# A change to a kernel

A Trainium2 kernel in Tile for eight cores. Each change is traced through the code before it is run; then its result is given, and at the end why.

## The inputs

From the reference program:

~~~python
kernel_name = 'mk_seq_postln_d1_jaxref_r8_1ad984'
~~~

The reference program's inputs, by name, type and shape, before any split over the cores:

~~~text
L0_attn_x: bfloat16 [8, 512, 256]
L0_attn_Wq: bfloat16 [256, 256]
L0_attn_Wk: bfloat16 [64, 256]
L0_attn_Wv: bfloat16 [64, 256]
L0_attn_Wo: bfloat16 [256, 256]
L0_ffn_w_gate: bfloat16 [256, 1024]
L0_ffn_w_up: bfloat16 [256, 1024]
L0_ffn_w_down: bfloat16 [1024, 256]
~~~

## The kernel

This version passes the check below.

~~~python
import numpy as np
import ml_dtypes
import concourse.bass as bass
import concourse.tile as tile
from concourse import mybir
BF = mybir.dt.bfloat16
F32 = mybir.dt.float32
A = mybir.AluOpType
F = mybir.ActivationFunctionType
SCALE = 8.0 ** -0.5
EPS = 1e-5
S, D, H, G = 512, 256, 32, 8
SETS = [(0, 0), (0, 1), (0, 2), (1, 0), (1, 1), (1, 2), (2, 0), (2, 1)]
BLOCKS = [(0, 128), (128, 128), (256, 128), (384, 64), (448, 64)]
def input_shard_spec():
    return {"L0_attn_x": (("core_a", "core_b", "hbm"), None, None)}
def _consts():
    ident = np.eye(128, dtype=np.float32)
    pq = np.zeros((128, 256), np.float32)
    for i in range(3):
        for r in range(4):
            for d in range(8):
                rho, col = 32 * i + 8 * r + d, 32 * r + 8 * i + d
                pq[rho, col] = 1.0
                e, sgn = (d - 4, 1.0) if d >= 4 else (d + 4, -1.0)
                pq[32 * i + 8 * r + e, 128 + col] = sgn
    pkv = np.zeros((128, 192), np.float32)
    for g in range(G):
        for d in range(8):
            c = 8 * g + d
            pkv[c, c] = 1.0
            e, sgn = (d - 4, 1.0) if d >= 4 else (d + 4, -1.0)
            pkv[8 * g + e, 64 + c] = sgn
            pkv[64 + c, 128 + c] = 1.0
    sel = np.zeros((128, 8, 128), np.float32)
    ones = np.zeros((128, 24), np.float32)
    par_of = (np.arange(128) // 32) % 2
    ones[:, 16] = par_of == 0
    ones[:, 17] = par_of == 1
    for s, (t, i) in enumerate(SETS):
        for r in range(4):
            for d in range(8):
                sel[8 * s + d, s, 32 * r + 8 * i + d] = 1.0
                sel[64 + 8 * s + d, s, 32 * r + 8 * i + d] = 1.0
            ones[32 * r + 24 + i, 2 * s + r % 2] = 1.0
            ones[32 * r + 27 + i, 2 * s + r % 2] = 1.0
    inv = 1.0 / 10000.0 ** (np.arange(0, 8, 2, dtype=np.float32) / 8)
    fr = np.einsum("i,j->ij", np.arange(S, dtype=np.float32), inv.astype(np.float32))
    emb = np.concatenate([fr, fr], -1)
    cos = np.tile(np.cos(emb).T, (16, 1))
    sin = np.tile(np.sin(emb).T, (16, 1))
    kcs = np.concatenate([cos[:64], sin[64:]], 0)
    return ident, pq, pkv, ones, cos, sin, kcs, sel
def kernel(tc, ins, outs):
    nc = tc.nc
    out = outs[0]
    x = ins["L0_attn_x"]
    ident, pq, pkv, ones, cos, sin, kcs, sel = _consts()
    bf = ml_dtypes.bfloat16
    cat = lambda *ps: np.ascontiguousarray(np.concatenate(ps, 1))
    c_a = nc.inline_tensor(cat(ident, pkv).astype(bf), name="c_a")
    c_b = nc.inline_tensor(cat(kcs).astype(bf), name="c_b")
    c_c = nc.inline_tensor(cat(pq, cos[:, :128], sin[:, :128], sel[:, 0, :]).astype(bf), name="c_c")
    c_d = nc.inline_tensor(cat(cos[:, 128:], sin[:, 128:]).astype(bf), name="c_d")
    c_e = nc.inline_tensor(np.ascontiguousarray(sel[:, 1:].reshape(128, 896)).astype(bf), name="c_e")
    c_f = nc.inline_tensor(np.ascontiguousarray(ones), name="c_f")
    import contextlib
    with contextlib.ExitStack() as es:
        cp = es.enter_context(tc.tile_pool(name="const", bufs=1))
        wp = es.enter_context(tc.tile_pool(name="work", bufs=2))
        pp = es.enter_context(tc.tile_pool(name="probs", bufs=4))
        psS = es.enter_context(tc.tile_pool(name="psS", bufs=2, space=bass.MemoryType.PSUM))
        psM = es.enter_context(tc.tile_pool(name="psM", bufs=4, space=bass.MemoryType.PSUM))
        ms = contextlib.ExitStack()
        ms.enter_context(tc.manual_schedule(engines={mybir.EngineType.PE, mybir.EngineType.Activation, mybir.EngineType.DVE, mybir.EngineType.Pool}))
        ca = cp.tile([128, 320], BF, name="ca")
        kcst = cp.tile([128, S], BF, name="kcst")
        cc_ = cp.tile([128, 640], BF, name="cc_")
        trig = cp.tile([128, 2, 384], BF, name="trig")
        selt = cp.tile([128, 7, 128], BF, name="selt")
        onesf = cp.tile([128, 24], F32, name="onesf")
        xs = cp.tile([128, 4, D], BF, name="xs")
        wq = cp.tile([96, 3, D], BF, name="wq")
        wkv = cp.tile([128, D], BF, name="wkv")
        wo = cp.tile([128, 2, D], BF, name="wo")
        wg = cp.tile([128, 2, 1024], BF, name="wg")
        wu = cp.tile([128, 2, 1024], BF, name="wu")
        wd = cp.tile([128, 2, 4, D], BF, name="wd")
        xv = x[0, :, :].rearrange("(t p) d -> p t d", p=128)
        nc.scalar.dma_start(out=ca[:], in_=c_a[:, :])
        nc.sync.dma_start(out=wkv[:64, :], in_=ins["L0_attn_Wk"][:, :])
        nc.sync.dma_start(out=wkv[64:, :], in_=ins["L0_attn_Wv"][:, :])
        nc.scalar.dma_start(out=xs[:, 0:2, :], in_=xv[:, 0:2, :])
        nc.sync.dma_start(out=xs[:, 2:4, :], in_=xv[:, 2:4, :])
        nc.scalar.dma_start(out=kcst[:], in_=c_b[:, :])
        nc.sync.dma_start(out=wq[:, 0:2, :], in_=ins["L0_attn_Wq"][0:192, :].rearrange("(t p) d -> p t d", p=96))
        nc.sync.dma_start(out=cc_[:], in_=c_c[:, :])
        nc.sync.dma_start(out=onesf[:], in_=c_f[:, :])
        nc.sync.dma_start(out=wq[:64, 2, :], in_=ins["L0_attn_Wq"][192:256, :])
        nc.sync.dma_start(out=selt[:], in_=c_e[:, :].rearrange("p (a s) -> p a s", a=7))
        nc.sync.dma_start(out=trig[:], in_=c_d[:, :].rearrange("p (a s) -> p a s", a=2))
        nc.sync.dma_start(out=wo[:], in_=ins["L0_attn_Wo"][:, :].rearrange("(t p) d -> p t d", p=128))
        nc.sync.dma_start(out=wg[:], in_=ins["L0_ffn_w_gate"][:, :].rearrange("(t p) i -> p t i", p=128))
        nc.sync.dma_start(out=wu[:], in_=ins["L0_ffn_w_up"][:, :].rearrange("(t p) i -> p t i", p=128))
        nc.sync.dma_start(out=wd[:], in_=ins["L0_ffn_w_down"][:, :].rearrange("(h j r) n -> j h r n", h=2, r=4))
        idt = ca[:, 0:128]
        pkvt = ca[:, 128:320]
        pqt = cc_[:, 0:256]
        trig0 = cc_[:, 256:512].rearrange("p (a s) -> p a s", a=2)
        sel0 = cc_[:, 512:640]
        zero = cp.tile([128, 512], BF, name="zero")
        nc.vector.memset(zero[:], 0.0)
        mhalf = cp.tile([128, 1], F32, name="mhalf")
        nc.gpsimd.memset(mhalf[:], -0.5)
        id2 = cp.tile([128, 128], BF, name="id2")
        nc.gpsimd.tensor_scalar(id2[:], idt, 2.0, None, op0=A.mult)
        xT = cp.tile([128, 2, S], BF, name="xT")
        wqT = cp.tile([128, 3, 2, 256], BF, name="wqT")
        wkvT = cp.tile([128, 2, 192], BF, name="wkvT")
        woT = cp.tile([128, 2, D], BF, name="woT")
        QT = cp.tile([128, 3, S], BF, name="QT")
        KR = cp.tile([128, S], BF, name="KR")
        KF = cp.tile([128, 8, S], BF, name="KF")
        KP = [[cp.tile([128, S], BF, name="KP%d_%d" % (i, j)) for j in range(2)] for i in range(8)]
        V = cp.tile([128, 4, G, 9], BF, name="V")
        nc.gpsimd.memset(V[:, :, :, 8:9], 1.0)
        work = [0.0]
        def mm(o_, l_, r_, start, stop):
            nc.tensor.matmul(o_, l_, r_, start=start, stop=stop)
            n = 1
            for k in r_.shape[1:]:
                n *= k
            work[0] += n * l_.shape[0] / 128.0
        def tr(o_, i_, id_):
            nc.tensor.transpose(o_, i_, id_)
            work[0] += i_.shape[1] * i_.shape[0] / 128.0
        def warm(dst, n):
            nc.tensor.matmul(dst, zero[:, 0:128], zero[:, 0:n], start=True, stop=True)
            work[0] += n
        du = psM.tile([128, 512], F32, name="du", tag="om")
        for _ in range(6):
            warm(du[:], 512)
        pkw = psM.tile([128, 2, 192], F32, name="pkw", tag="om")
        for kt in range(2):
            mm(pkw[:, kt, :], wkv[:, kt * 128:(kt + 1) * 128], pkvt, True, True)
        nc.vector.tensor_copy(wkvT[:], pkw[:])
        pt = [psM.tile([128, 2, 256], BF, name="ptx", tag="om") for _ in range(2)]
        for hf in range(2):
            for tt in range(2):
                for kt in range(2):
                    tr(pt[hf][:, kt, tt * 128:(tt + 1) * 128], xs[:, 2 * hf + tt, kt * 128:(kt + 1) * 128], idt)
        nc.vector.tensor_copy(xT[:, :, 0:256], pt[0][:])
        nc.scalar.copy(xT[:, :, 256:512], pt[1][:])
        scA = psS.tile([128, 1024], F32, name="sc", tag="sc")
        scB = psS.tile([128, 1024], F32, name="sc", tag="sc")
        def wq_t(t, dst):
            n = 96 if t < 2 else 64
            for kt in range(2):
                mm(dst[:, kt * 256:(kt + 1) * 256], wq[:n, t, kt * 128:(kt + 1) * 128], pqt[:n, :], True, True)
        def q_mm(t, c0, cn, da, dr):
            for o_, lo in ((da, 0), (dr, 128)):
                for kt in range(2):
                    mm(o_, wqT[:, t, kt, lo:lo + 128], xT[:, kt, c0:c0 + cn], kt == 0, kt == 1)
        def q_rope(dst, pa, pr, shape, cos_, sin_):
            ta = wp.tile([128, 384], BF, name="ta")
            tb = wp.tile([128, 384], BF, name="tb")
            n = 1
            for k in shape:
                n *= k
            va, vb = ta[:, 0:n], tb[:, 0:n]
            if len(shape) == 2:
                va, vb = (v.rearrange("p (t q) -> p t q", t=shape[0]) for v in (va, vb))
            nc.vector.tensor_tensor(va, pa, cos_, op=A.mult)
            nc.vector.tensor_tensor(vb, pr, sin_, op=A.mult)
            nc.vector.tensor_tensor(dst, va, vb, op=A.add)
        pka = psM.tile([128, 512], F32, name="pka", tag="om")
        for hf in range(2):
            for kt in range(2):
                mm(pka[:, hf * 256:(hf + 1) * 256], wkvT[:, kt, 0:128], xT[:, kt, hf * 256:(hf + 1) * 256], kt == 0, kt == 1)
        for hf in range(2):
            cs = slice(hf * 256, (hf + 1) * 256)
            nc.vector.tensor_tensor(KR[:, cs], pka[:, cs], kcst[:, cs], op=A.mult)
        wq_t(0, scA[:, 0:512])
        nc.scalar.copy(wqT[:, 0].rearrange("p k c -> p (k c)"), scA[:, 0:512])
        wq_t(1, scA[:, 512:1024])
        nc.scalar.copy(wqT[:, 1].rearrange("p k c -> p (k c)"), scA[:, 512:1024])
        pk = psM.tile([128, 512], F32, name="pk", tag="om")
        mm(pk[:], sel0, KR[:], True, True)
        q_mm(0, 0, 128, scB[:, 0:128], scB[:, 128:256])
        wq_t(2, scB[:, 512:1024])
        nc.scalar.activation(KP[0][0][:], pk[:], F.Identity, scale=onesf[:, 16:17], bias=onesf[:, 0:1])
        q_rope(QT[:, 0, 0:128], scB[:, 0:128], scB[:, 128:256], (128,), trig0[:, 0, :], trig0[:, 1, :])
        nc.scalar.copy(wqT[:, 2].rearrange("p k c -> p (k c)"), scB[:, 512:1024])
        nc.vector.tensor_scalar(KP[0][1][:], pk[:], onesf[:, 17:18], onesf[:, 1:2], op0=A.mult, op1=A.add)
        def setup_rest():
            def kp_set(s, tag, engs):
                pk = psM.tile([128, 512], F32, name="pk", tag="om")
                mm(pk[:], selt[:, s - 1, :], KR[:], True, True)
                nc.vector.tensor_copy(KF[:, s, :], pk[:])
                for par in range(2):
                    engs[par].tensor_scalar(KP[s][par][:], KF[:, s, :], onesf[:, 16 + par:17 + par], onesf[:, 2 * s + par:2 * s + par + 1], op0=A.mult, op1=A.add)
            kp_set(1, "u", (nc.vector, nc.vector))
            pv = psM.tile([128, 4, 64], F32, name="pv", tag="om")
            for kt in range(4):
                for k2 in range(2):
                    mm(pv[:, kt, :], xT[:, k2, kt * 128:(kt + 1) * 128], wkvT[:, k2, 128:192], k2 == 0, k2 == 1)
            nc.vector.tensor_copy(V[:, :, :, 0:8], pv[:].rearrange("p k (g d) -> p k g d", g=G))
            yield
            kp_set(2, "om", (nc.vector, nc.gpsimd))
            yield
            kp_set(3, "om", (nc.gpsimd, nc.gpsimd))
            yield
            pa = psM.tile([128, 2, 128], F32, name="pa", tag="om")
            pr = psM.tile([128, 2, 128], F32, name="pr", tag="om")
            for t in (1, 2):
                q_mm(t, 0, 128, pa[:, t - 1, :], pr[:, t - 1, :])
            q_rope(QT[:, 1:3, 0:128], pa[:], pr[:], (2, 128), *(trig0[:, k:k + 1, :].to_broadcast([128, 2, 128]) for k in range(2)))
            yield
            tag = ["g", "u"]
            for step in (4, 5, "q0", 6, "q1", 7, "q2"):
                if isinstance(step, int):
                    kp_set(step, "om", (nc.gpsimd, nc.gpsimd))
                else:
                    t = int(step[1])
                    pa = psM.tile([128, 384], F32, name="pa", tag="om")
                    pr = psM.tile([128, 384], F32, name="pr", tag="om")
                    for o_, lo in ((pa, 0), (pr, 128)):
                        for kt in range(2):
                            mm(o_[:], wqT[:, t, kt, lo:lo + 128], xT[:, kt, 128:512], kt == 0, kt == 1)
                        if lo == 0:
                            yield
                    q_rope(QT[:, t, 128:512], pa[:], pr[:], (384,), trig[:, 0, :], trig[:, 1, :])
                yield
            woP = cp.tile([128, 2, 2, 128], BF, name="woP")
            for ot in range(2):
                nc.gpsimd.tensor_copy(woP[:, ot].rearrange("p j (h d) -> p j h d", d=8), wo[:, ot, :].rearrange("p (h j d) -> p j h d", j=2, d=8))
            yield
            pt = psM.tile([128, 2, D], BF, name="pto", tag="om")
            for kt in range(2):
                for ot in range(2):
                    tr(pt[:, kt, ot * 128:(ot + 1) * 128], woP[:, ot, kt, :], idt)
            nc.vector.tensor_copy(woT[:], pt[:])
        def scores_exp(b0, bn, heads, pad):
            sc = psS.tile([128, 1024], F32, name="sc", tag="sc")
            if pad > 0:
                warm(sc[:, 0:pad], pad)
            scv = sc[:].rearrange("p (b k j q) -> p b k j q", b=2, k=4, q=bn)
            for kt in range(4):
                for j in range(len(heads) // 2):
                    for b in range(2):
                        s, r = divmod(heads[j], 4)
                        p = 64 * b
                        mm(scv[:, b, kt, j, :], KP[s][r][p:p + 64, kt * 128:(kt + 1) * 128],
                           QT[p:p + 64, SETS[s][0], b0:b0 + bn], True, True)
            pr = pp.tile([128, 1024], BF, name="pr")
            nc.scalar.activation(pr[:], sc[:], F.Exp, scale=SCALE)
            return pr[:].rearrange("p (b k n) -> p b k n", b=2, k=4)
        def av(o, pr, heads, bn):
            for b in range(2):
                h = heads[0] + 2 * b
                for kt in range(4):
                    mm(o[:, h if bn == 128 else h // 2, :], pr[:, b, kt, :], V[:, kt, h // 4, :], kt == 0, kt == 3)
        def layernorm(dst, y, bn, eps):
            st = wp.tile([128, 6], F32, name="st")
            mv = wp.tile([128, 2], F32, name="mv")
            ve = wp.tile([128, 1], F32, name="ve")
            rs = wp.tile([128, 1], F32, name="rs")
            nc.vector.bn_stats(st[:bn, :], y)
            nc.vector.bn_aggr(mv[:bn, :], st[:bn, :])
            nc.vector.tensor_scalar(ve[:bn, :], mv[:bn, 1:2], eps, None, op0=A.add)
            nc.gpsimd.tensor_tensor(rs[:bn, :], ve[:bn, :], mhalf[:bn, :], op=A.pow)
            nc.vector.tensor_scalar(dst, y, mv[:bn, 0:1], rs[:bn, :], op0=A.subtract, op1=A.mult)
        ffn_done = [0]
        tail = [False]
        def post(bi, o):
            b0, bn = BLOCKS[bi]
            last = bi == len(BLOCKS) - 1
            def gap(n=1):
                for _ in range(n):
                    yield
            nh = H if bn == 128 else H // 2
            rd = wp.tile([128, H], F32, name="rd")
            on = wp.tile([128, 256], BF, name="on")
            nc.vector.reciprocal(rd[:, :nh], o[:, :, 8])
            if bn == 128:
                onv = on[:].rearrange("p (j h d) -> p h j d", j=2, d=8)
                ov = o[:].rearrange("p (h j) e -> p h j e", j=2)[:, :, :, 0:8]
                rv = rd[:].rearrange("p (h j) -> p h j", j=2).unsqueeze(3).to_broadcast([128, 16, 2, 8])
            else:
                onv = on[:, 0:128].rearrange("p (h d) -> p h d", d=8)
                ov = o[:, :, 0:8]
                rv = rd[:, :nh].unsqueeze(2).to_broadcast([128, nh, 8])
            nc.vector.tensor_tensor(onv, ov, rv, op=A.mult)
            yield from gap(3 if bn == 128 else 2)
            pt = psM.tile([128, 2, 128], BF, name="pt2", tag="om")
            if bn == 128:
                for j in range(2):
                    tr(pt[:, j, :], on[:, j * 128:(j + 1) * 128], idt)
            else:
                tr(pt[:, :, 0:64], on[:, 0:128], idt)
            oT = wp.tile([128, 2, 128], BF, name="oT")
            nc.vector.tensor_copy(oT[:, :, :bn], pt[:, :, :bn])
            yield from gap()
            pw = psM.tile([128, D], F32, name="pwo", tag="om")
            for kt in range(2):
                mm(pw[:bn, kt * 128:(kt + 1) * 128], xT[:, kt, b0:b0 + bn], idt, kt == 0, False)
            for kt in range(2):
                mm(pw[:bn, :], oT[:, kt, :bn], woT[:, kt, :], False, kt == 1)
            x1 = wp.tile([128, D], BF, name="x1", bufs=3)
            layernorm(x1[:bn, :], pw[:bn, :], bn, EPS)
            yield from gap(3)
            pt = psM.tile([128, 2, 128], BF, name="pt3", tag="om")
            for kt in range(2):
                tr(pt[:, kt, :bn], x1[:bn, kt * 128:(kt + 1) * 128], idt[:bn, :bn])
            x1T = wp.tile([128, 2, 128], BF, name="x1T")
            nc.vector.tensor_copy(x1T[:, :, :bn], pt[:, :, :bn])
            yield from gap()
            hs = []
            def up_half(pool_tile, w, hf, r0):
                for r in (r0, r0 + 1):
                    for kt in range(2):
                        mm(pool_tile[:, r, :bn], w[:, kt, bass.ds(hf * 512 + r, 128, step=4)], x1T[:, kt, :bn], kt == 0, kt == 1)
            while ffn_done[0] < bi:
                yield
            for hf in range(2):
                if last:
                    gu = psS.tile([128, 2, 4, 128], F32, name="gu", tag="sc")
                    pg, pu = gu[:, 0], gu[:, 1]
                else:
                    pg = psM.tile([128, 4, 128], F32, name="pg", tag="om")
                up_half(pg, wg, hf, 0)
                yield from gap()
                up_half(pg, wg, hf, 2)
                yield from gap()
                th = wp.tile([128, 4, 128], F32, name="th")
                silu = tail[0]
                if silu:
                    nc.scalar.activation(th[:, :, :bn], pg[:, :, :bn], F.Silu)
                else:
                    nc.scalar.activation(th[:, :, :bn], pg[:, :, :bn], F.Tanh, scale=0.5)
                if not last:
                    pu = psM.tile([128, 4, 128], F32, name="pu", tag="om")
                up_half(pu, wu, hf, 0)
                yield from gap()
                up_half(pu, wu, hf, 2)
                h = wp.tile([128, 4, 128], F32, name="h")
                a = wp.tile([128, 4, 128], F32, name="a")
                if silu:
                    nc.vector.scalar_tensor_tensor(h[:, :, :bn], th[:, :, :bn], 2.0, pu[:, :, :bn], op0=A.mult, op1=A.mult)
                    nc.scalar.activation(a[:, :, :bn], h[:, :, :bn], F.Abs)
                else:
                    g1 = wp.tile([128, 4, 128], F32, name="g1")
                    nc.vector.scalar_tensor_tensor(g1[:, :, :bn], th[:, :, :bn], 1.0, pg[:, :, :bn], op0=A.add, op1=A.mult)
                    nc.vector.tensor_tensor(h[:, :, :bn], g1[:, :, :bn], pu[:, :, :bn], op=A.mult)
                    nc.vector.tensor_scalar(a[:, :, :bn].bitcast(mybir.dt.int32), h[:, :, :bn].bitcast(mybir.dt.int32), 0x7FFFFFFF, None, op0=A.bitwise_and)
                mx = wp.tile([128, 2, 128], F32, name="mx")
                mn = wp.tile([128, 2, 128], F32, name="mn")
                av_ = a[:].rearrange("p (u v) q -> p u v q", v=2)
                nc.vector.tensor_tensor(mx[:, :, :bn], av_[:, :, 0, :bn], av_[:, :, 1, :bn], op=A.max)
                nc.vector.tensor_tensor(mn[:, :, :bn], av_[:, :, 0, :bn], av_[:, :, 1, :bn], op=A.min)
                lo = wp.tile([128, 128], F32, name="lo")
                hi = wp.tile([128, 128], F32, name="hi")
                th2 = wp.tile([128, 128], F32, name="th2")
                nc.vector.tensor_tensor(lo[:, :bn], mx[:, 0, :bn], mx[:, 1, :bn], op=A.min)
                nc.vector.tensor_tensor(hi[:, :bn], mn[:, 0, :bn], mn[:, 1, :bn], op=A.max)
                nc.vector.tensor_tensor(th2[:, :bn], lo[:, :bn], hi[:, :bn], op=A.max)
                mk = wp.tile([128, 4, 128], BF, name="mk")
                nc.vector.tensor_tensor(mk[:, :, :bn], a[:, :, :bn], th2[:, :bn].unsqueeze(1).to_broadcast([128, 4, bn]), op=A.is_ge)
                hh = wp.tile([128, 4, 128], BF, name="hh", tag="hh", bufs=3)
                (nc.vector if last and hf else nc.gpsimd).tensor_tensor(hh[:, :, :bn], mk[:, :, :bn], h[:, :, :bn], op=A.mult)
                hs.append(hh)
            ffn_done[0] += 1
            yield from gap(2)
            pd = psM.tile([128, D], F32, name="pd", tag="om")
            for kt in range(2):
                mm(pd[:bn, kt * 128:(kt + 1) * 128], x1T[:, kt, :bn], id2[:], kt == 0, False)
            for hf in range(2):
                for r in range(4):
                    mm(pd[:bn, :], hs[hf][:, r, :bn], wd[:, hf, r, :], False, hf == 1 and r == 3)
                if hf == 0:
                    yield from gap(4)
            ob = wp.tile([bn, D], BF, name="ob", tag="ob%d" % bi, bufs=1)
            every = cp.tile([bn, 8, D], BF, name="every%d" % bi)
            layernorm(ob[:bn, :], pd[:bn, :], bn, 4 * EPS)
            with tc.collective(replica_groups=[list(range(8))], shared_outs=[every[:]], sems=1) as cc:
                (recv,) = cc.sems
                cc.remote_dma_broadcast_einops(every[:], ob[:], remote_sem=recv, repeat="R p f -> S p R f")
                cc.wait_inc(recv, 16, acquire=[every[:]])
            nc.sync.dma_start(out=out[:, b0:b0 + bn, :].rearrange("r p f -> p r f"), in_=every[:bn])
            yield
        chunks = []
        for bi, (b0, bn) in enumerate(BLOCKS):
            if bn == 128:
                hl = [[4 * s + par, 4 * s + par + 2] for s in range(8) for par in range(2)]
            else:
                hl = [[4 * s + r for r in range(4)] for s in range(8)]
            for heads in hl:
                chunks.append((bi, b0, bn, heads, heads is hl[-1]))
        LAG = 2
        os_, prs = {}, {}
        active = [setup_rest()]
        def advance():
            for g in reversed(list(active)):
                if next(g, "end") == "end":
                    active.remove(g)
        def do_av(c):
            bi, b0, bn, heads, last = chunks[c]
            if bi not in os_:
                os_[bi] = psM.tile([128, H if bn == 128 else H // 2, 9], F32, name="o", tag="om")
            av(os_[bi], prs.pop(c), heads, bn)
            if last:
                active.append(post(bi, os_[bi]))
        for c, (bi, b0, bn, heads, last) in enumerate(chunks):
            pad = 0 if c == 0 else int(min(512, max(0, 950 - work[0])))
            work[0] = -pad
            prs[c] = scores_exp(b0, bn, heads, pad)
            if c >= LAG:
                do_av(c - LAG)
            advance()
        for c in range(len(chunks) - LAG, len(chunks)):
            do_av(c)
        ms.close()
        tail[0] = True
        while active:
            for g in reversed(list(active)):
                with tc.high_priority() if g is active[-1] else contextlib.nullcontext():
                    if next(g, "end") == "end":
                        active.remove(g)
~~~

## The check

Each version is built for the chip and then run in the instruction-level simulator with its race detector on. The run must end, and the outputs must be finite and agree with the reference within bounds. A version can fail by a data race, a semaphore race, a deadlock, NaN or inf, wrong values, a read of memory that it has not written, or a refusal by the build. The simulator fills memory that was never written with NaN and refuses most reads of bytes that still belong to an earlier tile. Tile gives a tile its slot at its first write; tiles of one tag take their slots in the order in which the code first writes them, while other ready work may be reordered; a deadlock over slots is found when the kernel is built. The race detector takes semaphore waits and drains, with what follows from them, as order. Queue order serves between TensorE's matmuls and transposes, except in the row-tile case below; on another engine it does not order a compute instruction's write after an earlier compute instruction's read, whatever the distance. It also counts as data races, when nothing orders them, two engines on one PSUM bank and 32-partition quadrant, reads included; two matmuls from different row tiles of one tiling mode into one bank and quadrant; and two Pool instructions in which different Q7 cores both read or both write the same 16 partitions, the cores being counted from each operand's start partition. A wait on an engine's compute instruction covers its earlier compute instructions. Most reads of SBUF or PSUM bytes last written under another tensor's name are refused, padding included.

## Change 1, to the kernel above

~~~diff
--- before.py
+++ after.py
@@ -11,7 +11,7 @@
 EPS = 1e-5
 S, D, H, G = 512, 256, 32, 8
 SETS = [(0, 0), (0, 1), (0, 2), (1, 0), (1, 1), (1, 2), (2, 0), (2, 1)]
-BLOCKS = [(0, 128), (128, 128), (256, 128), (384, 64), (448, 64)]
+BLOCKS = [(0, 128), (128, 128), (256, 64), (320, 64), (384, 64), (448, 64)]
 def input_shard_spec():
     return {"L0_attn_x": (("core_a", "core_b", "hbm"), None, None)}
 def _consts():
~~~

### Trace

1. The diff has one hunk: `BLOCKS` replaces `(256, 128)` by `(256, 64), (320, 64)`. There are now six blocks. This alters the chunk list, the start times of `post`, the `ob%d`/`every%d` tiles, the use of tag "om" in `psM` (bufs=4), and the query ranges.

2. Shapes. A 64-row block takes heads in fours, giving 8 chunks, against 16 for a 128-row block. The total is 16+16+8·4 = 64 chunks, as before. For block 2, `scv` is (b=2, k=4, j=2, q=64) = 1024 columns. `tr(pt[:, :, 0:64], on[:, 0:128], idt)` yields 128 columns. The ranges 256..319 and 320..383 lie inside `QT`'s 512 columns, and their last column is written by `q2` before iteration 15. This is the same form as blocks 384 and 448, and nothing overruns.

3. Space. One more `every` (8·256·2 = 4096 B) and one more `ob` (512 B) add 4608 B per partition. `const` comes to roughly 90 KiB, `work` to roughly 40 KiB and `probs` to 8 KiB, far below the usable 208 KiB. PSUM pools are unchanged: `psS` 2×2 banks plus `psM` 4 banks, all 8 banks of the partition.

4. Start of each post. `do_av(c - LAG)` with LAG 2 appends `post` at its last chunk. Block 0 ends at chunk 15, start iteration 17; block 1 at chunk 31, start 33; block 2 at chunk 39, start 41; block 3 at chunk 47, start 49; block 4 at chunk 55, start 57. Before, block 2 started at 49, sixteen iterations after block 1; now it starts eight after.

5. Segments of `post`, one per `advance`. For bn=128: 0 reads `o`; 3 `pt2`; 4 `pwo`; 7 `pt3`; 8 `pg` first half; 9 second half; 10 `pu` first half; 11 `pu` second half, its readers, next `pg`; 12, 13; 14 ends with `ffn_done[0] += 1`; 16 allocates `pd`; 20 finishes `pd`. For bn=64, `gap(3 if bn == 128 else 2)` moves everything after segment 0 one earlier: `pt2` at 2, `pg` at 7, `pu` at 8+1 = 9, readers at 10, `pd` at 15..19.

6. Does the `while ffn_done[0] < bi` line stall block 2? Post 1 increments at 33+14 = 47, making 2. Post 2 reaches the test at 41+7 = 48, so it passes at once.

7. Which "om" tiles are open from iteration 48?
 - 48: `o` of block 3 (chunks 40..47, iterations 42..49) and post 2's `pg`.
 - 49: post 3 segment 0 reads `o` of block 3, which frees it; post 2 finishes `pg`; post 1 segment 16 opens `pd`, which stays open until 33+20 = 53. Open: `pg`, `pd`.
 - 50: `do_av(48)` opens `o` of block 4, held until iteration 57. Post 2 segment 9 opens `pu`. Open: `o`, `pg`, `pu`, `pd`, four of four.
 - 51: `advance` walks `reversed(list(active))`, so the order is post 3, post 2, post 1. Post 3 segment 2 (49+2) traces the first `tr` into `pt2`, a fifth tile of tag "om".

8. Can any of the four be released before that transpose? `pu` is still to receive `up_half(pu, wu, hf, 2)`, traced in post 2's segment 10, after post 3's turn in the same iteration. `pg` is last read by `scalar_tensor_tensor(g1...)` in that segment. `pd` awaits the hf=1 matmuls at iteration 53. `o` awaits further `av` matmuls through iteration 57. Each release needs a later TensorE instruction, or for `pg` a VectorE instruction traced after post 3's turn.

9. Could the scheduler put post 2's work first? `tc.manual_schedule(engines={... PE, Activation, DVE, Pool})` holds through the loop, since `ms.close()` comes after it; and tiles of one tag are first written in code order. The `pg` path also sits behind VectorE's copy of `pt2` into `oT`, traced earlier on that queue. So `pt2` waits for a slot whose release stands behind it.

10. Does this count condemn the earlier block list too? There post 1's `pd` spans 49..53 and post 2 (start 49) opens `pg` only at 57, after `pd` has gone. At 60 `o`, `pg`, `pu` and `pwo` make four. The count peaks at four, consistent with its passing.

11. Remaining places: the sixth collective has its own `every5`, and the output slices tile 0..511 without overlap. The tail gives `psS` tiles only to the last block, still recognised by `len(BLOCKS) - 1`. Nothing earlier fails.

12. Forecast: the slot cycle at iteration 51 is fixed by the program order and shows up when the kernel is built. It precedes any simulated value, so a deadlock is expected.

Verdict before the run: it deadlocks (chance of passing: 4 in 100).

### Result

The version deadlocked.

~~~text
concourse.bass_interp.DeadlockException: Deadlock detected!
Tile pt2_1783 (needed by I-1784, InstMatmult from kernel.py::135) is waiting for a slot of tag 'om' of pool 'psM' (bufs=4); all of that tag's slots are held by o_1739, pd_1713, pg_1672, pu_1750.
If the tiles on a line above must be live at the same time, raise bufs= for their tag or give some of them another tag.
Core 0, ins I-1786, InstTensorCopy from kernel.py::302 deadlocked waiting for instruction I-1784, InstMatmult from kernel.py::135 to complete in instruction I-1786
Core 0, ins I-1787, InstMatmult from kernel.py::129 deadlocked waiting for instruction I-1784, InstMatmult from kernel.py::135 to start in instruction I-1787
Core 0, ins I-1788, InstMatmult from kernel.py::129 deadlocked waiting for instruction I-1787, InstMatmult from kernel.py::129 to start in instruction I-1788
Core 0, ins I-1789, InstMatmult from kernel.py::129 deadlocked waiting for instruction I-1788, InstMatmult from kernel.py::129 to start in instruction I-1789
Core 0, ins I-1794, InstTensorScalarPtr from kernel.py::353 deadlocked waiting for instruction I-1786, InstTensorCopy from kernel.py::302 to start in instruction I-1794
Core 0, ins I-1795, InstTensorTensor from kernel.py::354 deadlocked waiting for instruction I-1794, InstTensorScalarPtr from kernel.py::353 to complete in instruction I-1795
Core 0, ins I-1795, InstTensorTensor from kernel.py::354 deadlocked waiting for instruction I-1788, InstMatmult from kernel.py::129 to complete in instruction I-1795
Core 0, ins I-1795, InstTensorTensor from kernel.py::354 deadlocked waiting for instruc
~~~

## Trying a fix

Steps 7 and 8 found it: o_1739, pg_1672, pu_1750 and pd_1713 fill psM's four "om" slots when pt2_1783 needs one. PSUM is full, so a repair must keep one post's pd apart from the next one's pg and pu: count ffn_done after pd. A third x1T covers the waiting posts.

~~~diff
--- before.py
+++ after.py
@@ -313,5 +313,5 @@
             for kt in range(2):
                 tr(pt[:, kt, :bn], x1[:bn, kt * 128:(kt + 1) * 128], idt[:bn, :bn])
-            x1T = wp.tile([128, 2, 128], BF, name="x1T")
+            x1T = wp.tile([128, 2, 128], BF, name="x1T", bufs=3)
             nc.vector.tensor_copy(x1T[:, :, :bn], pt[:, :, :bn])
             yield from gap()
@@ -370,5 +370,4 @@
                 (nc.vector if last and hf else nc.gpsimd).tensor_tensor(hh[:, :, :bn], mk[:, :, :bn], h[:, :, :bn], op=A.mult)
                 hs.append(hh)
-            ffn_done[0] += 1
             yield from gap(2)
             pd = psM.tile([128, D], F32, name="pd", tag="om")
@@ -380,4 +379,5 @@
                 if hf == 0:
                     yield from gap(4)
+            ffn_done[0] += 1
             ob = wp.tile([bn, D], BF, name="ob", tag="ob%d" % bi, bufs=1)
             every = cp.tile([bn, 8, D], BF, name="every%d" % bi)
~~~

Beside o there is now either pg with pu or pd, plus one of pt2, pwo and pt3, each closed in its own segment: four at most. Post 2 begins pg at 54 and pd at 62. In the tail posts 3, 4 and 5 hold x1T together, which bufs=3 covers for 512 B more. The remaining risk is a scheduling or semaphore fault in the longer tail, judged small. Chance of passing: 84 in 100.

The patched version passed the check.

The run confirms that the slot cycle is gone and that no second fault shows; the patched version was not run on a chip. The patch cures the fault for the check. Too strong is "a repair must keep one post's pd apart": tracing `pt2` after `post` 2's `pu` readers would also break this cycle. Given up, for the later pairs of neighbouring posts too and not only for 1 and 2, is the earlier one's `pd` overlapping the next one's FFN. No run tested `bufs=3` alone.

## Why change 1 failed

The deciding rule is the fixed engine order: inside `tc.manual_schedule` each listed engine, TensorE and VectorE among them, issues its instructions in code order, and here "om" of `psM` has `bufs=4`. When all slots are taken, a new tile therefore needs a slot whose last use does not itself stand behind the new tile's first write, by queue order or by a dependency. Here the remaining `pu` matmuls stand behind the transpose into `pt2` in TensorE's order, and so do the readers of `pg` and `pu` in VectorE's, through the copy of `pt2`. The original list was protected because `post` 2 opened `pg` only at 57, after `post` 1's `pd` had ended at 53.

On a chip. The build stops while the instructions are being ordered, so no program exists and nothing reaches a chip.

The trace in hindsight. The decisive work is steps 7 and 8, which hold: the count of open tiles, and the order of the generators within one iteration. The result bears out step 9 as well: I-1787 waits for I-1784, and I-1794 for I-1786.

In the patched version `ffn_done[0]` becomes 2 at iteration 53, so `post` 2 opens `pg` at 54, when `post` 1's `pd` has been read.

To carry over. When work blocks of an interleaved generator schedule are split, recompute each generator's start iteration and count the tiles of each tag still open at every first write, including the order in which generators run within one iteration.
